# Splitting the spectrum spread between ScalarE and VectorE by PSUM bank instead of by output part, with its counts and waits

A Trainium2 kernel in raw Bass, reviewed for correctness before it was run.

## The reference

~~~python
import numpy as np
import jax
import jax.numpy as jnp
def _softmax(x, axis=-1):
    return jax.nn.softmax(x, axis=axis)
def _gelu(x):
    return jax.nn.gelu(x, approximate=True)
def _silu(x):
    return jax.nn.silu(x)
def _sigmoid(x):
    return jax.nn.sigmoid(x)
def _layernorm(x, axis=-1, eps=1e-05):
    m = jnp.mean(x, axis=axis, keepdims=True)
    v = jnp.var(x, axis=axis, keepdims=True)
    return (x - m) / jnp.sqrt(v + eps)
def _scatter_add(tgt, idx, src, axis=0):
    return tgt.at[idx].add(src)
def _segment_sum(src, seg, n):
    return jax.ops.segment_sum(src, seg, n)
kernel_name = 'mk_conv_seq_d2_conv_nhwc384_r2_1a9451'
def setup_inputs(seed: int=0):
    np.random.seed(seed)
    _w = jnp.asarray
    def _rec_inputs():
        import jax
        import jax.numpy as jnp
        _gk = jax.random.key(seed)
        x = -0.0004039 + 1 * jax.random.normal(jax.random.fold_in(_gk, 1), (8, 32, 32, 192), jnp.float32)
        return x
    x = _rec_inputs()
    def _L0_conv_setup():
        import jax, jax.numpy as jnp
        import numpy as np
        DIM = 192
        H = 32
        W = 32
        NB = 8
        BS = DIM // NB
        WF = W // 2 + 1
        EPS = 1e-05
        def _layernorm(x, g, b):
            mu = jnp.mean(x, axis=-1, keepdims=True)
            var = jnp.mean(jnp.square(x - mu), axis=-1, keepdims=True)
            return (x - mu) * jax.lax.rsqrt(var + EPS) * g + b
        key = jax.random.key(seed)
        ks = jax.random.split(key, 8)
        scale = 0.02
        x = jax.random.normal(ks[0], (8, H, W, DIM), dtype=jnp.float32)
        w1 = scale * jax.random.normal(ks[1], (H, WF, NB, BS, BS, 2), dtype=jnp.float32)
        b1 = scale * jax.random.normal(ks[2], (H, WF, NB, BS, 2), dtype=jnp.float32)
        norm1_w = jnp.ones((DIM,), jnp.float32)
        norm1_b = jnp.zeros((DIM,), jnp.float32)
        norm2_w = jnp.ones((DIM,), jnp.float32)
        norm2_b = jnp.zeros((DIM,), jnp.float32)
        lim1 = 1.0 / np.sqrt(DIM)
        lim2 = 1.0 / np.sqrt(4 * DIM)
        mlp_w1 = jax.random.uniform(ks[3], (DIM, 4 * DIM), jnp.float32, -lim1, lim1)
        mlp_b1 = jax.random.uniform(ks[4], (4 * DIM,), jnp.float32, -lim1, lim1)
        mlp_w2 = jax.random.uniform(ks[5], (4 * DIM, DIM), jnp.float32, -lim2, lim2)
        mlp_b2 = jax.random.uniform(ks[6], (DIM,), jnp.float32, -lim2, lim2)
        return {'x': x, 'w1': w1, 'b1': b1, 'norm1_w': norm1_w, 'norm1_b': norm1_b, 'norm2_w': norm2_w, 'norm2_b': norm2_b, 'mlp_w1': mlp_w1, 'mlp_b1': mlp_b1, 'mlp_w2': mlp_w2, 'mlp_b2': mlp_b2}
    _L0_conv_all = _L0_conv_setup()
    _L0_conv_in = {k: v for k, v in _L0_conv_all.items() if k in ('w1', 'b1', 'norm1_w', 'norm1_b', 'norm2_w', 'norm2_b', 'mlp_w1', 'mlp_b1', 'mlp_w2', 'mlp_b2')}
    del _L0_conv_all
    def _L1_conv_setup():
        import jax, jax.numpy as jnp
        import numpy as np
        B, H, W, C, T = (16, 32, 32, 192, 8)
        HID = int(4.0 * C)
        EPS = 1e-06
        def _ln(x, scale, bias):
            mu = jnp.mean(x, axis=-1, keepdims=True)
            var = jnp.mean(jnp.square(x - mu), axis=-1, keepdims=True)
            return (x - mu) * jax.lax.rsqrt(var + EPS) * scale + bias
        key = jax.random.key(seed)
        ks = jax.random.split(key, 8)
        w = lambda k, shape: jax.random.normal(k, shape, jnp.float32) * 0.02
        return {'x': jax.random.normal(ks[0], (B, H, W, C), jnp.float32), 'norm1_scale': jnp.ones((C,), jnp.float32), 'norm1_bias': jnp.zeros((C,), jnp.float32), 'Wu': w(ks[1], (C, C)), 'bu': jnp.zeros((C,), jnp.float32), 'Wg': w(ks[2], (C, C)), 'bg': jnp.zeros((C,), jnp.float32), 'A': w(ks[3], (C, C)), 'norm2_scale': jnp.ones((C,), jnp.float32), 'norm2_bias': jnp.zeros((C,), jnp.float32), 'mlp_w1': w(ks[4], (C, HID)), 'mlp_b1': jnp.zeros((HID,), jnp.float32), 'mlp_w2': w(ks[5], (HID, C)), 'mlp_b2': jnp.zeros((C,), jnp.float32)}
    _L1_conv_all = _L1_conv_setup()
    _L1_conv_in = {k: v for k, v in _L1_conv_all.items() if k in ('norm1_scale', 'norm1_bias', 'Wu', 'bu', 'Wg', 'bg', 'A', 'norm2_scale', 'norm2_bias', 'mlp_w1', 'mlp_b1', 'mlp_w2', 'mlp_b2')}
    del _L1_conv_all
    return {'x': x, 'L0_conv_w1': _L0_conv_in['w1'], 'L0_conv_b1': _L0_conv_in['b1'], 'L0_conv_norm1_w': _L0_conv_in['norm1_w'], 'L0_conv_norm1_b': _L0_conv_in['norm1_b'], 'L0_conv_norm2_w': _L0_conv_in['norm2_w'], 'L0_conv_norm2_b': _L0_conv_in['norm2_b'], 'L0_conv_mlp_w1': _L0_conv_in['mlp_w1'], 'L0_conv_mlp_b1': _L0_conv_in['mlp_b1'], 'L0_conv_mlp_w2': _L0_conv_in['mlp_w2'], 'L0_conv_mlp_b2': _L0_conv_in['mlp_b2'], 'L1_conv_norm1_scale': _L1_conv_in['norm1_scale'], 'L1_conv_norm1_bias': _L1_conv_in['norm1_bias'], 'L1_conv_Wu': _L1_conv_in['Wu'], 'L1_conv_bu': _L1_conv_in['bu'], 'L1_conv_Wg': _L1_conv_in['Wg'], 'L1_conv_bg': _L1_conv_in['bg'], 'L1_conv_A': _L1_conv_in['A'], 'L1_conv_norm2_scale': _L1_conv_in['norm2_scale'], 'L1_conv_norm2_bias': _L1_conv_in['norm2_bias'], 'L1_conv_mlp_w1': _L1_conv_in['mlp_w1'], 'L1_conv_mlp_b1': _L1_conv_in['mlp_b1'], 'L1_conv_mlp_w2': _L1_conv_in['mlp_w2'], 'L1_conv_mlp_b2': _L1_conv_in['mlp_b2']}
def reference(x, L0_conv_w1, L0_conv_b1, L0_conv_norm1_w, L0_conv_norm1_b, L0_conv_norm2_w, L0_conv_norm2_b, L0_conv_mlp_w1, L0_conv_mlp_b1, L0_conv_mlp_w2, L0_conv_mlp_b2, L1_conv_norm1_scale, L1_conv_norm1_bias, L1_conv_Wu, L1_conv_bu, L1_conv_Wg, L1_conv_bg, L1_conv_A, L1_conv_norm2_scale, L1_conv_norm2_bias, L1_conv_mlp_w1, L1_conv_mlp_b1, L1_conv_mlp_w2, L1_conv_mlp_b2):
    import jax
    import jax.numpy as jnp
    def _L0_conv_ref(x, w1, b1, norm1_w, norm1_b, norm2_w, norm2_b, mlp_w1, mlp_b1, mlp_w2, mlp_b2):
        import jax, jax.numpy as jnp
        import numpy as np
        DIM = 192
        H = 32
        W = 32
        NB = 8
        BS = DIM // NB
        WF = W // 2 + 1
        EPS = 1e-05
        def _layernorm(x, g, b):
            mu = jnp.mean(x, axis=-1, keepdims=True)
            var = jnp.mean(jnp.square(x - mu), axis=-1, keepdims=True)
            return (x - mu) * jax.lax.rsqrt(var + EPS) * g + b
        B, h, w, C = x.shape
        residual = x
        xn = _layernorm(x, norm1_w, norm1_b)
        xf = jnp.fft.rfft2(xn.astype(jnp.float32), axes=(1, 2), norm='ortho')
        xf = xf.reshape(B, h, w // 2 + 1, NB, BS)
        w1c = jax.lax.complex(w1[..., 0], w1[..., 1])
        b1c = jax.lax.complex(b1[..., 0], b1[..., 1])
        o1 = jnp.einsum('bhwni,hwnio->bhwno', xf, w1c) + b1c
        o1 = jax.lax.complex(jax.nn.relu(o1.real), jax.nn.relu(o1.imag))
        o1 = o1.reshape(B, h, w // 2 + 1, C)
        xs = jnp.fft.irfft2(o1, s=(h, w), axes=(1, 2), norm='ortho')
        xm = _layernorm(xs, norm2_w, norm2_b)
        hdn = jax.nn.gelu(xm @ mlp_w1 + mlp_b1, approximate=False)
        mlp_out = hdn @ mlp_w2 + mlp_b2
        return xs + residual + mlp_out
    def _L1_conv_ref(x, norm1_scale, norm1_bias, Wu, bu, Wg, bg, A, norm2_scale, norm2_bias, mlp_w1, mlp_b1, mlp_w2, mlp_b2):
        import jax, jax.numpy as jnp
        import numpy as np
        B, H, W, C, T = (16, 32, 32, 192, 8)
        HID = int(4.0 * C)
        EPS = 1e-06
        def _ln(x, scale, bias):
            mu = jnp.mean(x, axis=-1, keepdims=True)
            var = jnp.mean(jnp.square(x - mu), axis=-1, keepdims=True)
            return (x - mu) * jax.lax.rsqrt(var + EPS) * scale + bias
        xn = _ln(x, norm1_scale, norm1_bias)
        u = jnp.einsum('bhwc,cd->bhwd', xn, Wu) + bu
        g = jax.nn.sigmoid(jnp.einsum('bhwc,cd->bhwd', xn, Wg) + bg)
        def step(h, _):
            h = g * jnp.einsum('bhwc,cd->bhwd', h, A) + (1.0 - g) * u
            return (h, None)
        h_last, _ = jax.lax.scan(step, jnp.zeros_like(u), None, length=T)
        x = x + h_last
        xn2 = _ln(x, norm2_scale, norm2_bias)
        m = jax.nn.gelu(jnp.einsum('bhwc,cf->bhwf', xn2, mlp_w1) + mlp_b1)
        m = jnp.einsum('bhwf,fc->bhwc', m, mlp_w2) + mlp_b2
        return x + m
    def _gn(v, G=32, eps=1e-05):
        B_, H_, W_, C_ = v.shape
        g = v.reshape(B_, H_, W_, G, C_ // G)
        m = jnp.mean(g, axis=(1, 2, 4), keepdims=True)
        s = jnp.var(g, axis=(1, 2, 4), keepdims=True)
        return ((g - m) / jnp.sqrt(s + eps)).reshape(v.shape)
    def _ln_c(v, eps=1e-06):
        m = jnp.mean(v, axis=-1, keepdims=True)
        s = jnp.var(v, axis=-1, keepdims=True)
        return (v - m) / jnp.sqrt(s + eps)
    def _ln_t(v, eps=1e-05):
        m = jnp.mean(v, axis=-1, keepdims=True)
        s = jnp.var(v, axis=-1, keepdims=True)
        return (v - m) / jnp.sqrt(s + eps)
    def _to_tokens(v):
        B_, H_, W_, C_ = v.shape
        return v.reshape(B_, H_ * W_, C_)
    def _from_tokens(t, like):
        return t.reshape(like.shape)
    x = _L0_conv_ref(x, L0_conv_w1, L0_conv_b1, L0_conv_norm1_w, L0_conv_norm1_b, L0_conv_norm2_w, L0_conv_norm2_b, L0_conv_mlp_w1, L0_conv_mlp_b1, L0_conv_mlp_w2, L0_conv_mlp_b2)
    x = _L1_conv_ref(x, L1_conv_norm1_scale, L1_conv_norm1_bias, L1_conv_Wu, L1_conv_bu, L1_conv_Wg, L1_conv_bg, L1_conv_A, L1_conv_norm2_scale, L1_conv_norm2_bias, L1_conv_mlp_w1, L1_conv_mlp_b1, L1_conv_mlp_w2, L1_conv_mlp_b2)
    return x
_drawn_inputs = setup_inputs
def setup_inputs(seed=0):
    import zlib
    import numpy as np
    out = dict(_drawn_inputs(seed))
    spreads = {'L0_conv_norm1_w': (1.0, 0.2),
     'L0_conv_norm1_b': (0.0, 0.417),
     'L0_conv_norm2_w': (1.0, 0.2),
     'L0_conv_norm2_b': (0.0, 0.378),
     'L1_conv_norm1_scale': (1.0, 0.595),
     'L1_conv_norm1_bias': (0.0, 0.55),
     'L1_conv_bu': (0.0, 0.1),
     'L1_conv_bg': (0.0, 0.8),
     'L1_conv_norm2_scale': (1.0, 0.6),
     'L1_conv_norm2_bias': (0.0, 0.8),
     'L1_conv_mlp_b1': (0.0, 0.295),
     'L1_conv_mlp_b2': (0.0, 0.1)}
    factors = {'L0_conv_mlp_b1': 3.903, 'L0_conv_mlp_b2': 2.671, 'L1_conv_Wg': 2.778, 'L1_conv_A': 2.748}
    for name, (base, spread) in spreads.items():
        noise = np.random.default_rng([zlib.crc32(name.encode()), seed]).standard_normal(out[name].shape)
        drawn = base * np.exp(spread * noise) if base else spread * noise
        out[name] = jnp.asarray(drawn.astype(out[name].dtype))
    for name, factor in factors.items():
        out[name] = (out[name] * factor).astype(out[name].dtype)
    return out
~~~

## The kernel before

This version failed with a data race:

~~~text
PsumBankConflict: PSUM bank conflict (core 0): Activation READ(psF) and the earlier DVE READ(psF) both use PSUM bank 4, partitions 0-31, and nothing orders them: the earlier instruction is DVE instruction #220 and engine Activation is only synchronized with DVE instructions through #214. Two engines may not access one 2048-byte PSUM bank within the same 32-partition quadrant at the same time, reads included and whether or not their bytes overlap (here partitions 0-95 on DVE and 0-95 on Activation): the bank is one single-ported RAM per partition and the hardware does not arbitrate. On trn2 the NEFF runs to completion and NRT reports TRAINIUM_NC_ERROR_TYPE_PSUM_COLLISION (NRT_EXEC_COMPLETED_WITH_ERR, code 1004), a colliding read can return corrupted data and a colliding Activation or DVE write is mostly dropped; measured for every pairing of a PE write, an Activation read or write and a DVE read or write in one block, clean across quadrants and across banks. Order the two with a semaphore wait, or put them on different banks. (neuron-cc's scheduler fences such pairs, in a pass concourse does not run; Tile serializes the accesses to each PSUM bank.)
[cut]
~~~

Parts that the change does not touch are left out, as marked.

~~~python
import itertools
from contextlib import ExitStack
import numpy as np
import concourse.bass as bass
from concourse import mybir
F32 = mybir.dt.float32
F32R = mybir.dt.float32r
ALU = mybir.AluOpType
ACT = mybir.ActivationFunctionType
P = 128
B, H, W, C = 8, 32, 32, 192
WF = W // 2 + 1
NB, BS = 8, 24
HID = 4 * C
TOK = B * H * W
NT = TOK // P
TPB = NT // B
HH = P // W
HALF = C // 2
NH = NB // 2
NG = WF // 2
GT = 4
NGRP = NT // GT
LATE = 5 * TPB
GTOK = GT * P
MT = HID // P
C1 = C - P
STEPS = 8
RING = 4
EPS0, EPS1 = 1e-5, 1e-6
def dft_tables():
# ... lines 32 to 43 left out
    def order(shape, axes):
        return np.arange(P).reshape(shape).transpose(axes).reshape(-1)
    fwd_w = np.kron(eye, fw)[:, order((HH, NG, 4), (1, 0, 2))]
    inv_w = np.kron(eye, iw)[order((HH, NG, 4), (0, 2, 1))]
    spread = order((4, TPB, HH), (2, 0, 1))
    parts = order((2, 2, H), (1, 0, 2))
    halves = order((2, 2, 2, H // 2), (0, 2, 1, 3))
    fc = np.block([[co, -si], [si, co]])
    ic = np.block([[co, si], [-si, co]])
# ... lines 53 to 62 left out
    for s in range(2):
        inv_n[s, 2 * H * s:2 * H * (s + 1), H:2 * H] = ic[:, 0:H]
    inv_h = np.concatenate([m[halves][:, spread] for m in (inv_h, inv_0, inv_n[0], inv_n[1])], 1)
    return [np.ascontiguousarray(a.astype(np.float32)) for a in (fwd_w, inv_w, fwd_h[spread][:, parts], fwd_h0, inv_h)]
def block_ones():
    s = np.zeros((HALF + NH, 3, NH, B, 2 * H))
    for n in range(NH):
        s[HALF + n, 1, n] = 1
    s = s.reshape(HALF + NH, -1)
    s[0:HALF, 0:NH] = np.kron(np.eye(NH), np.ones((BS, 1)))
    return s.astype(np.float32)
def passed(eng, sem, value):
    if not isinstance(value, int) or value > 0:
        eng.wait_ge(sem, value)
def words(tile_):
    return itertools.cycle([tile_[:, k:k + 1] for k in range(tile_.shape[1])])
def held(nc, dve, scratch, sem, value):
    passed(dve, sem, value)
# ... lines 81 to 88 left out
class Shared:
    def __init__(self, nc, ctx, t):
        sb = lambda name, shape, dt=F32: ctx.enter_context(nc.sbuf_tensor(name, shape, dt))
# ... lines 92 to 97 left out
        self.sem = lambda name: ctx.enter_context(nc.semaphore(name))
# ... lines 99 to 106 left out
        self.XS = sb("XS", [P, NT, C])
        self.spectrum = sb("spectrum", [P, 3 * NH * B * 2 * H])
        self.raw = self.spectrum[:, 0:2 * HID + MT * C]
        self.x_back = [self.sem(f"x_back{r}") for r in range(RING)]
# ... lines 111 to 114 left out
    def load_vectors(self, eng):
# ... lines 116 to 123 left out
        with self.nc.allow_non_contiguous_dma(reason="vectors as columns"):
            for dst, src in loads:
                eng.dma_start(dst, src).then_inc(self.vectors_in, 16)
        return len(loads)
    def weights(self, ctx):
        sb = lambda name, shape, dt=F32: ctx.enter_context(self.nc.sbuf_tensor(name, shape, dt))
# ... lines 130 to 132 left out
    def mlp_loads(self, pre):
        t = self.t
        raw1 = self.raw[:, 0:2 * HID].rearrange("p (k f) -> p k f", k=2)
        raw2 = self.raw[:, 2 * HID:].rearrange("p (m c) -> p m c", m=MT)
        return [(raw1[:, 0, :], t[pre + "mlp_w1"][0:P]),
                (raw1[0:C1, 1, :], t[pre + "mlp_w1"][P:C]),
                (raw1[C1:P, 1, :], t[pre + "mlp_w1"][P:C]),
                (raw2, t[pre + "mlp_w2"].rearrange("(m p) c -> p m c", p=P))]
    def mlp_splits(self):
        raw1 = self.raw[:, 0:2 * HID].rearrange("p (k f) -> p k f", k=2)
        raw2 = self.raw[:, 2 * HID:].rearrange("p (m c) -> p m c", m=MT)
        return [(raw1[:, 0, :], self.w1h[:, 0, :], self.w1l[:, 0, :]),
                (raw1[:, 1, :], self.w1h[:, 1, :], self.w1l[:, 1, :]),
                (raw2, self.w2hl[:, :, 0, :], self.w2hl[:, :, 1, :])]
    def scan_loads(self):
# ... lines 148 to 151 left out
        loads += [(raw[:, A01_LOWER.start:A01_UPPER.stop], ws["A"][0:P, P:C])]
        for rows, order, diagonal in ((slice(0, C1), "UG", 0), (slice(C1, P), "GU", 1)):
            at = A11.start + C1 * diagonal
            loads += [(raw[rows, at:at + C1], ws["A"][P:C, P:C])]
            loads += [(raw[rows, UG11[diagonal].start + C1 * n:UG11[diagonal].start + C1 * (n + 1)], ws[k][P:C, P:C])
                      for n, k in enumerate(order)]
        loads += [(raw[:, UG01[0].start + C1 * n:UG01[0].start + C1 * (n + 1)], ws[k][0:P, P:C])
                  for n, k in enumerate("UGU")]
        return loads
    def scan_splits(self):
        cuts = [slice(0, SCAN_W // 2), slice(SCAN_W // 2, SCAN_W)]
        return [(self.raw[:, cut], self.wh[:, cut], self.wl[:, cut]) for cut in cuts]
W00, W10 = ({w: slice(2 * P * n + P * k, 2 * P * n + P * (k + 1)) for n, w in enumerate("UGA")} for k in range(2))
A01_UPPER, A01_LOWER = slice(6 * P, 7 * P), slice(6 * P + C1, 7 * P + C1)
A11 = slice(7 * P + C1, 8 * P + C1)
UG01 = [slice(8 * P + C1 * (k + 1), 9 * P + C1 * (k + 1)) for k in range(2)]
UG11 = [slice((9 + k) * P + 2 * C1, (10 + k) * P + 2 * C1) for k in range(2)]
SCAN_W = UG11[1].stop
def build(nc, t, out):
    with ExitStack() as ctx:
        sh = Shared(nc, ctx, t)
        F1 = nc.dram_tensor("rows_spectrum", [P, TPB, B * C], F32, kind="Internal").ap()
# ... lines 174 to 179 left out
def fourier(nc, t, sh, XS, F1):
    X = sh.X
    with ExitStack() as ctx:
        def sb(name, shape, dt=F32):
            return ctx.enter_context(nc.sbuf_tensor(name, shape, dt))
        def sem(name):
            return ctx.enter_context(nc.semaphore(name))
# ... lines 187 to 189 left out
        inv_h = sb("inv_h", [P, 4 * P])
        gamma = sb("gamma", [HALF, 2])
        beta = sb("beta", [HALF, 2])
        mask = sb("mask", [HALF, NH])
        gm = sb("gm", [HALF, 2, NH])
        ngm = sb("ngm", [HALF, 2, NH])
        dc = sb("dc", [HALF, 2, NH])
        st = sb("st", [P, TPB, 6])
        mvb = [sb(f"mvb{s}", [P, TPB, 2]) for s in range(2)]
        scratch = words(sb("scratch", [P, 16]))
        sd, rs, shift = ([sb(f"{n}{s}", [P, TPB]) for s in range(2)] for n in ("sd", "rs", "shift"))
        XT = 3
        slab = [XS[:, B * k:B * (k + 1), :] for k in range(XT + 4)]
        xt, xn, d1 = slab[0:XT], slab[XT:XT + 2], slab[XT + 2:XT + 4]
        Wt = [X[0:HALF + NH, NT // RING * r:NT // RING * (r + 1), :].rearrange("p a c -> p (a c)").rearrange(
            "p (k h o r) -> p k h o r", k=2, h=H, o=BS) for r in range(RING)]
        spectrum = [sb("spectrum0", [P, 3 * NH * B * 2 * H]), sh.spectrum]
        S = [spectrum[k][0:HALF + NH, :].rearrange("p (a n b f) -> p a n b f", a=3, n=NH, b=B) for k in range(2)]
        d2 = [sb(f"d2{k}", [P, B, C]) for k in range(2)]
        Y = [sb(f"Y{k}", [P, NH * B, 2, H // 2]) for k in range(2)]
        Z = [sb(f"Z{k}", [P, B, 2, NH, H]) for k in range(2)]
        Zn = sb("Zn", [P, B, NH, H])
        d3 = [sb(f"d3{k}", [P, B * C]) for k in range(2)]
        ps = ctx.enter_context(nc.psum_tensor("psF", [P, 8, 512], F32))
        row_table, consts, columns_in, ones_in = sem("row_table"), sem("consts"), sem("columns_in"), sem("ones_in")
        cleared, masked = sem("cleared"), sem("masked")
        x_in = [sem(f"x_in{s}") for s in range(XT)]
        stats, aggr, eps_in, rooted, recip, normed = (sem(n) for n in ("stats", "aggr", "eps_in", "rooted", "recip", "normed"))
        normed_a, rows_done, d1_done = sem("normed_a"), sem("rows_done"), sem("d1_done")
        f1_out = [sem(f"f1_out{s}") for s in range(2)]
        d2_in = [sem(f"d2_in{s}") for s in range(2)]
        w_in = [sem(f"w_in{r}") for r in range(RING)]
        hdft, spread_v, spread_a, shifted = sem("hdft"), sem("spread_v"), sem("spread_a"), sem("shifted")
        mixed, relu, turned, inv_done, d3_v, d3_a = (sem(n) for n in ("mixed", "relu", "turned", "inv_done", "d3_v", "d3_a"))
        x_v = t["x"].rearrange("b (t hh) w c -> t (hh w) b c", hh=HH)
        f1_r = F1.rearrange("(g j) t x -> g (j t) x", g=NG)
        w_v = t["L0_conv_w1"].rearrange("h k (s n) i o r -> s k (n i) h (o r)", s=2)
        b_v = t["L0_conv_b1"].rearrange("h k (s n) o r -> s k n h (o r)", s=2)
        units = [(0, 0), (0, 1), None] + [(g, s) for g in range(1, NG) for s in range(2)]
        UNITS = len(units)
        last_of = [2] + [2 * g + 2 for g in range(1, NG)]
        def operations(u, engine):
            if u in (0, 1):
                return 10 if engine == "v" else 6
            return 12 if units[u] is None else 6
        spread_by = {e: list(itertools.accumulate(operations(u, e) for u in range(UNITS))) for e in "va"}
        def col_bank(u):
            return 6 if u == 1 else 4
        block = ctx.enter_context(nc.Block())
        @block.sync
        def _(sp):
            sp.dma_start(fwd_w[:, :], t["fwd_w"]).then_inc(row_table, 16)
            with nc.allow_non_contiguous_dma(reason="vectors as columns"):
                for s in range(2):
                    for dst, name in ((gamma, "L0_conv_norm1_w"), (beta, "L0_conv_norm1_b")):
                        sp.dma_start(dst[:, s:s + 1], t[name].rearrange("(s c o) -> s c o", s=2, o=1)[s]).then_inc(columns_in, 16)
                sp.dma_start(mask[:, :], t["block_ones"][0:HALF, 0:NH]).then_inc(columns_in, 16)
            for k in range(2):
                sp.dma_start(spectrum[k][HALF:HALF + NH, :], t["block_ones"][HALF:HALF + NH, :]).then_inc(ones_in, 16)
            sp.wait_ge(x_in[XT - 1], 16)
            for u in range(UNITS):
                r = u % RING
                if u >= RING:
                    sp.wait_ge(mixed, 2 * (u - RING + 1))
                for k in range(2):
                    s, at = (k, WF - 1) if units[u] is None else (units[u][1], 2 * units[u][0] + k)
                    into = Wt[r][:, k].rearrange("p h o r -> p h (o r)")
                    sp.dma_start(into[0:HALF], w_v[s, at]).then_inc(w_in[r], 16)
                    sp.dma_start(into[HALF:HALF + NH], b_v[s, at]).then_inc(w_in[r], 16)
            def again(u):
                r = u % RING
                for k in (2 * r, 2 * r + 1):
                    sp.dma_start(X[:, B * k:B * (k + 1), :], x_v[k]).then_inc(sh.x_back[r], 16)
            for u in range(UNITS - RING, UNITS):
                sp.wait_ge(mixed, 2 * (u + 1))
                if u == UNITS - 2:
                    for dst, src in sh.mlp_loads("L0_conv_"):
                        sp.dma_start(dst, src).then_inc(sh.raw_in, 16)
                again(u)
        @block.gpsimd
        def _(pool):
            def load(k):
                if k >= XT:
# ... lines 273 to 291 left out
        def _(act):
# ... lines 293 to 295 left out
            def root(k):
                act.wait_ge(eps_in, k + 1)
                nc.scalar.activation(sd[k % 2][:, :], mvb[k % 2][:, :, 1], ACT.Sqrt).then_inc(rooted, 1)
            def normalise(k):
                s = k % 2
                act.wait_ge(recip, 2 * k + 2)
                passed(act, rows_done, 4 * (k - 1))
                for b in range(B // 2, B):
                    nc.scalar.activation(xn[s][:, b, :], xt[k % XT][:, b, :], ACT.Identity, bias=shift[s][:, b:b + 1],
                                         scale=rs[s][:, b:b + 1]).then_inc(normed_a, 1)
            def rows_out(k):
                s = k % 2
                for q in range(4):
                    act.wait_ge(rows_done, 4 * k + q + 1)
                    if q == 0:
                        passed(act, f1_out[s], 16 * (k // 2))
                    nc.scalar.activation(d1[s][:, 2 * q:2 * q + 2, :],
                                         ps[:, 4 * s + q, 0:2 * C].rearrange("p (t c) -> p t c", t=2),
                                         ACT.Copy).then_inc(d1_done, 1)
            root(0)
            for k in range(TPB):
                normalise(k)
                if k + 1 < TPB:
                    root(k + 1)
                rows_out(k)
            def spectrum_rows(g):
                act.dma_start(d2[g % 2][:, :, :].rearrange("p b c -> p (b c)"), f1_r[g]).then_inc(d2_in[g % 2], 16)
            for s in range(2):
                act.wait_ge(f1_out[s], 16 * TPB // 2)
            for g in range(2):
                spectrum_rows(g)
            act.wait_ge(masked, 5)
            def spread(u):
                act.wait_ge(hdft, u + 1)
                if u >= 2:
                    act.wait_ge(mixed, 2 * (u - 1))
                v = ps[0:HALF, col_bank(u):col_bank(u) + 2, :].rearrange("p q x -> p (q x)").rearrange(
                    "p (b r f) -> p r b f", b=B, r=2)
                halves = range(2) if units[u] is None else (None,)
                for s in halves:
                    cut, of = (slice(0, 2 * H), units[u][1]) if s is None else (slice(s * H, (s + 1) * H), s)
                    for part, n in [(0, n) for n in range(NH)] + [(2, n) for n in (2, 3)]:
                        scale = (ngm if part == 0 else gm)[:, of, n:n + 1]
                        nc.scalar.activation(S[u % 2][0:HALF, part, n, :, cut], v[:, 1, :, cut], ACT.Copy,
                                             scale=scale).then_inc(spread_a, 1)
            def rectify(u):
                if u >= 2:
                    act.wait_ge(turned, u - 1)
                for q in range(2):
                    act.wait_ge(mixed, 2 * u + q + 1)
                    nc.scalar.activation(
                        Y[u % 2][:, :, :, 8 * q:8 * q + 8].rearrange("p m r h -> p h r m"),
                        ps[:, 2 * (u % 2) + q, :].rearrange("p (h r m) -> p h r m", h=8, r=2), ACT.Relu).then_inc(relu, 1)
            def inverse_out(g, half):
                j = 2 * half + 1
                act.wait_ge(inv_done, 4 * g + j + 1)
                if g >= 2 and half == 0:
                    for k in range(TPB):
                        act.wait_ge(sh.rows_in[g % 2][k], 16 * (g // 2))
                nc.scalar.activation(d3[g % 2][:, 384 * j:384 * j + 384], ps[:, 7, 0:384], ACT.Copy).then_inc(d3_a, 1)
            spread(0)
            spread(1)
            for u in range(UNITS):
                rectify(u)
                if u + 2 < UNITS:
                    spread(u + 2)
                    for g in range(NG - 2):
                        if u + 2 == last_of[g]:
                            spectrum_rows(g + 2)
                for g in range(NG):
                    if u == last_of[g] + 1:
                        inverse_out(g, 0)
                    elif u == last_of[g] + 2:
                        inverse_out(g, 1)
            inverse_out(NG - 2, 1) if last_of[NG - 2] + 2 >= UNITS else None
            for half in range(2):
                inverse_out(NG - 1, half)
        @block.vector
        def _(dve):
            nc.vector.memset(ps[:, 0:4, :].rearrange("p q x -> p (q x)"), 0.0).then_inc(cleared, 1)
# ... lines 376 to 382 left out
                held(nc, dve, scratch, normed_a, TPB // 2 * (k - 1))
                held(nc, dve, scratch, stats, TPB * (k + 1))
                for b in range(B):
                    nc.vector.bn_aggr(mvb[s][:, b, :], st[:, b, :]).then_inc(aggr, 1)
                dve.wait_ge(aggr, TPB * (k + 1))
                nc.vector.tensor_scalar(mvb[s][:, :, 1], mvb[s][:, :, 1], EPS0, None, ALU.add).then_inc(eps_in, 1)
            def scales(k):
                s = k % 2
                dve.wait_ge(rooted, k + 1)
                nc.vector.reciprocal(rs[s][:, :], sd[s][:, :]).then_inc(recip, 1)
                dve.wait_ge(recip, 2 * k + 1)
                nc.vector.scalar_tensor_tensor(shift[s][:, :], mvb[s][:, :, 0], -1.0, rs[s][:, :], ALU.mult,
                                               ALU.mult).then_inc(recip, 1)
            def normalise(k):
                s = k % 2
                passed(dve, rows_done, 4 * (k - 1))
                for b in range(B // 2):
                    nc.vector.tensor_scalar(xn[s][:, b, :], xt[k % XT][:, b, :], mvb[s][:, b, 0:1], rs[s][:, b:b + 1],
                                            ALU.subtract, ALU.mult).then_inc(normed, 1)
            measure(0)
            for k in range(TPB):
                scales(k)
                if k + 1 < TPB:
                    measure(k + 1)
                normalise(k)
            dve.wait_ge(columns_in, 16 * 5)
            for s in range(2):
                nc.vector.tensor_scalar(gm[:, s, :], mask[:, :], gamma[:, s:s + 1], None, ALU.mult).then_inc(masked, 1)
                nc.vector.tensor_scalar(dc[:, s, :], mask[:, :], beta[:, s:s + 1], float(np.sqrt(H * W)), ALU.mult,
                                        ALU.mult).then_inc(masked, 1)
            dve.wait_ge(masked, 4)
            nc.vector.tensor_scalar(ngm[:, :, :], gm[:, :, :], -1.0, None, ALU.mult).then_inc(masked, 1)
            def spread(u):
                dve.wait_ge(hdft, u + 1)
                if u >= 2:
                    dve.wait_ge(mixed, 2 * (u - 1))
                v = ps[0:HALF, col_bank(u):col_bank(u) + 2, :].rearrange("p q x -> p (q x)").rearrange(
                    "p (b r f) -> p r b f", b=B, r=2)
                halves = range(2) if units[u] is None else (None,)
                for s in halves:
                    cut, of = (slice(0, 2 * H), units[u][1]) if s is None else (slice(s * H, (s + 1) * H), s)
                    for part, n in [(1, n) for n in range(NH)] + [(2, n) for n in (0, 1)]:
                        nc.vector.tensor_scalar(S[u % 2][0:HALF, part, n, :, cut], v[:, part - 1, :, cut], gm[:, of, n:n + 1],
                                                None, ALU.mult).then_inc(spread_v, 1)
                if u < 2:
                    dve.wait_ge(spread_v, spread_by["v"][u] - NH)
                    for n in range(NH):
                        nc.vector.tensor_scalar(S[u][0:HALF, 1, n, :, 0], S[u][0:HALF, 1, n, :, 0], dc[:, u, n:n + 1],
                                                None, ALU.add).then_inc(spread_v, 1)
            def turn(u):
                dve.wait_ge(relu, 2 * (u + 1))
                if units[u] is None:
                    into = Zn[:, :, :, :]
                else:
                    g, s = units[u]
                    passed(dve, inv_done, 4 * (g - 1))
                    into = Z[g % 2][:, :, s, :, :]
                nc.vector.transpose(into.rearrange("p b n o -> p n b o"),
                                    Y[u % 2][:, :, :, :].rearrange("p m r h -> p m (r h)")).then_inc(turned, 1)
            def inverse_out(g, half):
                j = 2 * half
                dve.wait_ge(inv_done, 4 * g + j + 1)
                if g >= 2 and half == 0:
                    for k in range(TPB):
                        dve.wait_ge(sh.rows_in[g % 2][k], 16 * (g // 2))
                nc.vector.tensor_copy(d3[g % 2][:, 384 * j:384 * j + 384], ps[:, 6, 0:384]).then_inc(d3_v, 1)
            spread(0)
            spread(1)
            for u in range(UNITS):
                turn(u)
                if u + 2 < UNITS:
                    spread(u + 2)
                for g in range(NG):
                    if u == last_of[g] + 1:
                        inverse_out(g, 0)
                    elif u == last_of[g] + 2:
                        inverse_out(g, 1)
            inverse_out(NG - 2, 1) if last_of[NG - 2] + 2 >= UNITS else None
            for half in range(2):
                inverse_out(NG - 1, half)
        @block.tensor
        def _(pe):
            pe.wait_ge(row_table, 16)
# ... lines 466 to 475 left out
            def spread_done(u):
                pe.wait_ge(spread_v, spread_by["v"][u])
                pe.wait_ge(spread_a, spread_by["a"][u])
            def columns(u):
                g = 0 if units[u] is None else units[u][0]
                pe.wait_ge(d2_in[g % 2], 16 * (g // 2 + 1))
                if u >= 2:
                    spread_done(0 if u == 2 else u - 1)
                at = col_bank(u)
                for b in range(B):
                    bank, col = at + b // 4, P * (b % 4)
                    if units[u] is None:
                        for s in range(2):
                            out = ps[0:HALF, bank, col:col + P].rearrange("p (r f) -> p r f", r=2)[:, :, H * s:H * (s + 1)]
                            mm = pe.matmul(out, d2[0][:, b, HALF * s:HALF * (s + 1)], fwd_h0[:, P:], start=True, stop=True)
                    else:
                        s = units[u][1]
                        mm = pe.matmul(ps[0:HALF, bank, col:col + P], d2[g % 2][:, b, HALF * s:HALF * (s + 1)],
                                       fwd_h0[:, 0:P] if g == 0 else fwd_h[:, :], start=True, stop=True)
                mm.then_inc(hdft, 1)
            def products(u):
# ... lines 497 to 501 left out
                for hl in range(H // 2):
                    q, col = hl // 8, 2 * NH * B * (hl % 8)
                    if hl % 8 == 0 and u >= 2:
                        pe.wait_ge(relu, 2 * (u - 2) + q + 1)
                    for part in range(2):
                        for j in range(4):
                            k, h = j // 2, H // 2 * (j % 2) + hl
                            mm = pe.matmul(ps[H * j:H * j + BS, 2 * (u % 2) + q, col:col + 2 * NH * B],
                                           Wt[r][:, k, h, :, part],
                                           S[u % 2][:, 1 - part:3 - part, :, :, k * H + h].rearrange("p a n b -> p (a n b)"),
                                           start=(part == 0), stop=(part == 1), skip_group_check=True)
                    if hl % 8 == 7:
                        mm.then_inc(mixed, 1)
            def inverse(g, half):
# ... lines 516 to 518 left out
                for j in (2 * half, 2 * half + 1):
# ... lines 520 to 522 left out
                    out = ps[:, 6 + j % 2, 0:2 * C]
                    mm = pe.matmul(out, inv_h[:, P if g == 0 else 0:2 * P if g == 0 else P], z[:, 4 * NH * j:4 * NH * (j + 1)],
                                   start=True, stop=(g > 0), skip_group_check=True)
                    if g == 0:
# ... lines 527 to 547 left out
def inverse_rows(nc, t, sh, XS):
    mv = sh.mv
    with ExitStack() as ctx:
        def sb(name, shape, dt=F32):
            return ctx.enter_context(nc.sbuf_tensor(name, shape, dt))
        def sem(name):
            return ctx.enter_context(nc.semaphore(name))
# ... lines 555 to 559 left out
        ps = ctx.enter_context(nc.psum_tensor("psI", [P, 8, 512], F32))
# ... lines 561 to 576 left out
        def _(act):
            def slab(k):
                for q in range(4):
                    at = B * k + 2 * q
                    act.wait_ge(rows_done, 4 * k + q + 1)
                    nc.scalar.activation(XS[:, at:at + 2, :],
                                         ps[:, 4 * (k % 2) + q, 0:2 * C].rearrange("p (t c) -> p t c", t=2),
                                         ACT.Copy).then_inc(xs_done, 1)
            for k in range(4):
                slab(k)
# ... lines 587 to 611 left out
def high_parts(scalar, act, splits, loaded, count, done):
    act.wait_ge(loaded, count)
    for raw, hi, lo in splits:
        scalar.activation(hi, raw, ACT.Copy).then_inc(done, 1)
def low_parts(nc, pool, splits, hi_done, lo_done):
    for n, (raw, hi, lo) in enumerate(splits):
        pool.wait_ge(hi_done, n + 1)
        nc.gpsimd.tensor_tensor(lo, raw, hi.bitcast(F32), ALU.subtract).then_inc(lo_done, 1)
def mlp(nc, t, sh, pre, wname, bname, gelu, eps, XS, out):
    X, mv, ident = sh.X, sh.mv, sh.ident
    SRC = X if XS is None else XS
# ... lines 623 to 625 left out
    with ExitStack() as ctx:
        def sb(name, shape, dt=F32):
            return ctx.enter_context(nc.sbuf_tensor(pre + name, shape, dt))
        def sem(name):
            return ctx.enter_context(nc.semaphore(pre + name))
# ... lines 631 to 636 left out
        hhi, hlo = sb("hhi", [P, MT, GTOK], F32R), sb("hlo", [P, MT, GTOK], F32R)
        part = sb("part", [P, 2, C])
        st = sb("st", [P, GT, 6])
        mvb = sb("mvb", [P, GT, 2])
        late = NT - 4 * GT if XS is None else LATE
        LT = GT
        LG = (NT - late) // LT
        st_x, mv_x = sb("st_x", [P, LT, 6]), sb("mv_x", [P, LT, 2])
        stats_x, aggr_x, filed_x = sem("stats_x"), sem("aggr_x"), sem("filed_x")
        first_tiles, late_tiles = slice(0, late), slice(late, NT)
        scratch = words(sb("scratch", [P, 16]))
        filed = sem("filed")
        ps = ctx.enter_context(nc.psum_tensor(pre + "ps", [P, 8, 512], F32))
        TB, RB, AB = 0, 2, 4
# ... lines 651 to 655 left out
        N = NGRP
        loads, splits = (sh.scan_loads(), sh.scan_splits()) if out is None else ([], [])
        zeroed = sem("zeroed")
        block = ctx.enter_context(nc.Block())
        @block.sync
        def _(sp):
            if loads:
                sp.wait_ge(zeroed, 2)
                for dst, src in loads:
                    sp.dma_start(dst, src).then_inc(loaded, 16)
            if out is not None:
                o_v = out.rearrange("b (t hh) w c -> t (hh w) b c", hh=HH)
                def store(n, tiles):
# ... lines 669 to 676 left out
        def _(pool):
# ... lines 678 to 680 left out
            def group(i):
                if XS is None:
                    pool.wait_ge(normed, GT * (i + 1))
                for k in range(GT):
                    nc.gpsimd.tensor_tensor(X[:, GT * i + k, :], X[:, GT * i + k, :], b2[:, :],
                                            ALU.add).then_inc(biased if XS is None else based, 1)
                if XS is not None:
                    pool.wait_ge(based, GT * (i + 1))
                    tiles = bass.ds(GT * i, GT)
                    nc.gpsimd.tensor_tensor(X[:, tiles, :], X[:, tiles, :], XS[:, tiles, :], ALU.add).then_inc(biased, GT)
            if XS is not None:
                for back in sh.x_back:
                    pool.wait_ge(back, 2 * 16)
# ... lines 694 to 698 left out
        def _(act):
# ... lines 700 to 704 left out
            def channels(i):
                for k in range(2):
                    act.wait_ge(tposed, 2 * i + k + 1)
                    passed(act, t_lo, 2 * (i - 1) + k + 1)
                    nc.scalar.activation(y[:, k, :], ps[:, TB + k, :], ACT.Identity, bias=bet[:, k:k + 1],
                                         scale=gam[:, k:k + 1]).then_inc(y_done, 1)
                for k, dst in enumerate((thi, tst)):
                    act.wait_ge(y_done, 2 * i + k + 1)
                    passed(act, fc1, MT * i)
                    nc.scalar.activation(dst[:, :], y[:, k, :], ACT.Copy).then_inc(t_hi, 1)
            def hidden(i, m):
                n = MT * i + m
# ... lines 717 to 720 left out
            def high(i, m):
                n = MT * i + m
                act.wait_ge(act1, n + 1)
                if m == 0:
                    passed(act, fc2, GT * i)
                nc.scalar.activation(hhi[:, m, :], hf[:, m % 3, :], ACT.Copy).then_inc(h_hi, 1)
            def group(i):
                channels(i)
# ... lines 729 to 741 left out
        def _(dve):
# ... lines 743 to 762 left out
            def normalise(i):
                passed(dve, tposed, 2 * i)
                for k in range(GT):
                    n = GT * i + k
                    for to, fr in ((slice(0, C), slice(0, C)), (slice(C, 2 * P), slice(P, C))):
                        ins = nc.vector.tensor_scalar(xn[:, k, to], SRC[:, n, fr], mv[:, n, 0:1],
                                                      rs[:, bass.ds(n, 1)], ALU.subtract, ALU.mult)
# ... lines 770 to 781 left out
            def output(i, k):
# ... lines 783 to 785 left out
                passed(dve, x_done, n - 1)
                nc.vector.tensor_tensor(part[:, k % 2, :], ps[:, AB + k, 0:C], X[:, n, :], ALU.add).then_inc(parted, 1)
                dve.wait_ge(parted, n + 1)
                nc.vector.tensor_tensor(X[:, n, :], ps[:, AB + k, C:2 * C], part[:, k % 2, :],
                                        ALU.add).then_inc(x_done, 1)
            def measure(i, k):
                if out is None:
                    n = GT * i + k
                    if k == 0:
# ... lines 795 to 797 left out
            def collect(i):
                if out is None:
                    passed(dve, filed, i)
                    held(nc, dve, scratch, stats, GT * (i + 1))
# ... lines 802 to 806 left out
            def group(i):
                head = isinstance(i, int) and i == 0
                low_channels(i)
                if not (isinstance(i, int) and i == N - 1):
# ... lines 811 to 889 left out
def gated_scan(nc, t, sh):
# ... lines 891 to 893 left out
    with ExitStack() as ctx:
        def sb(name, shape, dt=F32):
            return ctx.enter_context(nc.sbuf_tensor("sc_" + name, shape, dt))
        def sem(name):
            return ctx.enter_context(nc.semaphore("sc_" + name))
        NP = NT // (4 * GT)
        ST = 2 * GT
# ... lines 901 to 911 left out
        ps = ctx.enter_context(nc.psum_tensor("sc_ps", [P, 8, 512], F32))
# ... lines 913 to 917 left out
        Q = [{n: sem(f"{n}{c}") for n in names} for c in range(2)]
        loads, splits = sh.mlp_loads("L1_conv_"), sh.mlp_splits()
        MM = 3 * (2 + STEPS - 1)
        HL = 3 * (STEPS - 1)
        ROUNDS = [("back", 0, 0), ("back", 0, 1), ("back", 0, 2), ("turn", 1, 0), ("turn", 1, 1), ("back", 0, 3),
                  ("turn", 1, 2), ("back", 1, 0), ("back", 1, 1), ("back", 1, 2), ("back", 1, 3),
                  ("turn", 0, 0), ("turn", 0, 1), ("turn", 0, 2)]
        BRING = {(3, 0): 0, (3, 1): 1, (4, 0): 2}
        NORM0 = {(1, 0): 0, (1, 1): 1, (2, 0): 2, (2, 1): 3}
        NORM1 = {(4, 1): 0, (5, 0): 1, (5, 1): 2, (6, 0): 3}
        LAST_BANKS = [6, 7, 2, 0, 1, 5, 3, 4]
        TILES = (2, 0, 1)
        place = {j: n + 1 for n, j in enumerate(TILES)}
        SUMMED = (1, 3, STEPS - 1)
        LL = 3 + 2 * (STEPS - 2)
# ... lines 933 to 971 left out
        def _(act):
# ... lines 973 to 985 left out
            def channels(m, c, tiles=range(3)):
                for j in tiles:
                    act.wait_ge(tposed, 3 * m + j + 1)
                    passed(act, y_lo, 3 * m + j - 1)
                    nc.scalar.activation(y[:, (3 * c + j) % 2, :], ps[:, bank_of["turn", c, j], :], ACT.Identity,
                                         bias=bet[:, column(j)], scale=gam[:, column(j)]).then_inc(y_done, 1)
                    act.wait_ge(y_done, 3 * m + j + 1)
                    nc.scalar.activation(ych[c][:, j, :], y[:, (3 * c + j) % 2, :], ACT.Copy).then_inc(y_hi, 1)
            def branch(i, c, w):
                q = Q[c]
# ... lines 996 to 1008 left out
            def high(i, c, s):
                q = Q[c]
                for j in TILES:
                    if s == 0:
                        act.wait_ge(q["fixed"], 3 * i + place[j])
                        nc.scalar.activation(hi[c][:, j, :], nfix[c][:, j, :], ACT.Copy,
                                             scale=-1.0).then_inc(q["h_hi"], 1)
                    else:
                        act.wait_ge(q["h_done"], HL * i + 3 * (s - 1) + place[j])
                        if j == 2:
                            act.wait_ge(q["mm"], MM * i + 3 * (s + 2))
                        nc.scalar.activation(hi[c][:, j, :], value(c, s)[:, j, :], ACT.Copy).then_inc(q["h_hi"], 1)
            def pair(i):
                branch(i, 0, "U")
# ... lines 1023 to 1045 left out
        def _(dve):
# ... lines 1047 to 1086 left out
            def add_back(i, c, k, bank):
# ... lines 1088 to 1090 left out
                for a, b, part in ((0, P, v[:, 0:2 * P]), (P, C, v[:, 2 * P:])):
                    dst = X[:, bass.ds(m * ST, ST), a:b].rearrange("p (h j) c -> p h j c", h=2)[:, :, k]
                    nc.vector.tensor_tensor(dst, dst, part.rearrange("p (h c) -> p h c", h=2), ALU.add).then_inc(x_done, 1)
            def measure(i, n):
                if n % ST == 0:
# ... lines 1096 to 1146 left out
        def _(pe):
# ... lines 1148 to 1180 left out
            def turn_round(i, c, j):
                bank_free(i, "turn", c, j)
                turn(2 * i + 1 if c else 2 * i + 2, c, j)
            def product(c, w, h, l, high_in, low_in, midway=None, third_free=None):
                def bank(b):
                    return ps[:, 3 * c + b, :]
# ... lines 1187 to 1243 left out
            def advance(i, c, s):
                q = Q[c]
                last = isinstance(i, int) and (i, c, s) == (NP - 1, 1, STEPS - 1)
                def low_in(j):
                    if j == 0 and s > 1:
                        pe.wait_ge(q["first_lo"], (STEPS - 2) * i + s - 1)
                    else:
                        pe.wait_ge(q["h_lo"], lows(i, s - 1, j))
                product(c, "A", hi[c], lo[c], lambda j: pe.wait_ge(q["h_hi"], HL * i + 3 * (s - 1) + place[j]),
                        low_in,
                        (lambda: last_back(0)) if last else None)
# ... lines 1255 to 1283 left out
_OUT = (B, H, W, C)
def kernel(**inputs):
# ... lines 1286 to 1291 left out
    t = {k: nc.dram_tensor(f"in_{k}", a.shape, mybir.dt.from_np(a.dtype), kind="ExternalInput").ap()
         for k, a in arrays.items()}
    out = nc.dram_tensor("out_0", _OUT, F32, kind="ExternalOutput").ap()
# ... lines 1295 to 1298 left out
~~~

## The change

The two engines that copy the column transform out of PSUM used to read the same two banks at once, which the simulator refused. The spread is now divided by batch: VectorE handles batches 0 to 3 from the first bank and ScalarE batches 4 to 7 from the second. Each engine produces all three parts (negated imaginary, real, imaginary) for its own batches. The operation counts are now 3 × NH for each slot, plus NH on VectorE for u < 2, and the DC correction waits for both engines because it covers all eight batches.

~~~diff
--- before.py
+++ after.py
@@ -228,12 +228,15 @@
         units = [(0, 0), (0, 1), None] + [(g, s) for g in range(1, NG) for s in range(2)]
         UNITS = len(units)
         last_of = [2] + [2 * g + 2 for g in range(1, NG)]
         def operations(u, engine):
-            if u in (0, 1):
-                return 10 if engine == "v" else 6
-            return 12 if units[u] is None else 6
+            halves = 2 if units[u] is None else 1
+            return 3 * NH * halves + (NH if u < 2 and engine == "v" else 0)
         spread_by = {e: list(itertools.accumulate(operations(u, e) for u in range(UNITS))) for e in "va"}
+        def slots(u):
+            if units[u] is None:
+                return [(slice(H * s, H * (s + 1)), s) for s in range(2)]
+            return [(slice(0, 2 * H), units[u][1])]
         def col_bank(u):
             return 6 if u == 1 else 4
         block = ctx.enter_context(nc.Block())
         @block.sync
@@ -328,16 +331,13 @@
             def spread(u):
                 act.wait_ge(hdft, u + 1)
                 if u >= 2:
                     act.wait_ge(mixed, 2 * (u - 1))
-                v = ps[0:HALF, col_bank(u):col_bank(u) + 2, :].rearrange("p q x -> p (q x)").rearrange(
-                    "p (b r f) -> p r b f", b=B, r=2)
-                halves = range(2) if units[u] is None else (None,)
-                for s in halves:
-                    cut, of = (slice(0, 2 * H), units[u][1]) if s is None else (slice(s * H, (s + 1) * H), s)
-                    for part, n in [(0, n) for n in range(NH)] + [(2, n) for n in (2, 3)]:
+                v = ps[0:HALF, col_bank(u) + 1, :].rearrange("p (b r f) -> p r b f", b=B // 2, r=2)
+                for cut, of in slots(u):
+                    for part, n in itertools.product(range(3), range(NH)):
                         scale = (ngm if part == 0 else gm)[:, of, n:n + 1]
-                        nc.scalar.activation(S[u % 2][0:HALF, part, n, :, cut], v[:, 1, :, cut], ACT.Copy,
+                        nc.scalar.activation(S[u % 2][0:HALF, part, n, B // 2:, cut], v[:, int(part != 1), :, cut], ACT.Copy,
                                              scale=scale).then_inc(spread_a, 1)
             def rectify(u):
                 if u >= 2:
                     act.wait_ge(turned, u - 1)
@@ -415,18 +415,17 @@
             def spread(u):
                 dve.wait_ge(hdft, u + 1)
                 if u >= 2:
                     dve.wait_ge(mixed, 2 * (u - 1))
-                v = ps[0:HALF, col_bank(u):col_bank(u) + 2, :].rearrange("p q x -> p (q x)").rearrange(
-                    "p (b r f) -> p r b f", b=B, r=2)
-                halves = range(2) if units[u] is None else (None,)
-                for s in halves:
-                    cut, of = (slice(0, 2 * H), units[u][1]) if s is None else (slice(s * H, (s + 1) * H), s)
-                    for part, n in [(1, n) for n in range(NH)] + [(2, n) for n in (0, 1)]:
-                        nc.vector.tensor_scalar(S[u % 2][0:HALF, part, n, :, cut], v[:, part - 1, :, cut], gm[:, of, n:n + 1],
+                v = ps[0:HALF, col_bank(u), :].rearrange("p (b r f) -> p r b f", b=B // 2, r=2)
+                for cut, of in slots(u):
+                    for part, n in itertools.product(range(3), range(NH)):
+                        scale = (ngm if part == 0 else gm)[:, of, n:n + 1]
+                        nc.vector.tensor_scalar(S[u % 2][0:HALF, part, n, 0:B // 2, cut], v[:, int(part != 1), :, cut], scale,
                                                 None, ALU.mult).then_inc(spread_v, 1)
                 if u < 2:
                     dve.wait_ge(spread_v, spread_by["v"][u] - NH)
+                    dve.wait_ge(spread_a, spread_by["a"][u])
                     for n in range(NH):
                         nc.vector.tensor_scalar(S[u][0:HALF, 1, n, :, 0], S[u][0:HALF, 1, n, :, 0], dc[:, u, n:n + 1],
                                                 None, ALU.add).then_inc(spread_v, 1)
             def turn(u):
~~~

## The check

The check is the build for the chip, then a run in the instruction-level simulator with its race detector on. The run must end, and the outputs must be finite and agree with the reference within bounds. The ways it can end:

A. it passes
B. a data race: two accesses to the same memory (SBUF, PSUM or DRAM) that nothing orders, a PSUM bank conflict among them
C. a semaphore race: a wait that different increments can meet, or an increment or clear that is not ordered with a wait and can change what the wait sees
D. deadlock or hang: instructions wait on each other for ever, whether the build finds the cycle, the simulator stops, or the run times out
E. NaN or inf turns up in an output or on the way
F. wrong values: finite, but they differ from the reference by more than the check allows
G. a read of memory that was never written or still holds another tile's data, or an access out of bounds
H. the build refuses the kernel: no space, an operand or instruction that the hardware rules do not allow, or a check of the builder such as low-precision accumulation
I. the chip stops the program with an error

## The review, before the run

**Bank ownership.** `columns(u)` puts batch b in `at + b // 4`. VectorE reads `ps[0:HALF, col_bank(u), :]` and ScalarE reads `col_bank(u) + 1`, so the pairs are 4/5, or 6/7 for u = 1. No bank is now read by both engines inside a spread, which closes the reported conflict. `inverse_out` keeps the same split: VectorE on bank 6, ScalarE on bank 7.

**PE against the readers.** Both spreads wait `hdft >= u + 1`, which sits on the last matmul of the unit. `columns(2)` rewrites banks 4 and 5 after `spread_done(0)`. Later units wait for `spread_done(u - 1)`. `columns(1)` uses banks 6 and 7. Safe.

**Shapes and layout.** One bank is 512 = 4 × 2 × 64, so `b=B // 2, r=2` gives f = 64. Source `v[:, r, :, cut]` and target `S[..., 0:4 or 4:8, cut]` are both [96, 4, 64], or [96, 4, 32] for the unit that is `None`. `int(part != 1)` gives 1, 0, 1, the same sources as before. `ngm` goes to part 0 only. Safe.

**Counts.** `operations` gives VectorE 16, 16, 24, then 12, and ScalarE 12, 12, 24, then 12. The loops issue 3 × 4 per slot, plus four DC adds on VectorE for u < 2. The self-wait is 12 for u = 0 and 28 for u = 1. All match.

**DC add.** It reads and writes all eight batches at f = 0, half of them now written by ScalarE. The new `dve.wait_ge(spread_a, spread_by["a"][u])` waits for 12 and then 24. ScalarE's `spread(0)` and `spread(1)` need nothing from VectorE's spread, so there is no cycle.

**Reuse of S.** Both engines wait `mixed >= 2 * (u - 1)` before rewriting `S[u % 2]`. Their batch ranges are disjoint.

**Scalar operands: the least trusted place.** VectorE used to read only `gm` and `dc` here. Both are covered by `dve.wait_ge(masked, 4)`, since the four instructions of the loop over s write them. `ngm` is written by the fifth, after that wait: `nc.vector.tensor_scalar(ngm[:, :, :], gm[:, :, :], -1.0, ...).then_inc(masked, 1)`. ScalarE, its only earlier reader, has `act.wait_ge(masked, 5)`. VectorE has no wait for 5.

The new VectorE loop takes `scale = (ngm if part == 0 else gm)[:, of, n:n + 1]`, and `itertools.product(range(3), range(NH))` starts at part 0. So the first spread instruction reads `ngm[:, 0, 0:1]` as a per-partition scalar, directly behind the instruction that writes it. Only `dve.wait_ge(hdft, 1)` stands between them.

That wait does not imply `masked >= 5`. `hdft` comes from `columns(0)`, which waits for `d2_in`. ScalarE issues that DMA in `spectrum_rows(g)`, before its own wait on `masked`. The chain goes back through `f1_out`, `d1_done`, `rows_done` and `normed`, so it covers VectorE only through its last `normalise`. The later wait on `spread_v` comes after the four part-0 reads. `spread(1)` reads `ngm` too, but by then the self-wait of `spread(0)` has covered it.

Program order is not enough on this engine. The Trainium skill, "VectorE: DVE Perf Modes", says a same-engine read-after-write is not made safe by the drain, and names a [P, 1] result used as the next instruction's scalar. The kernel follows that rule elsewhere: `dve.wait_ge(recip, 2 * k + 1)`, `dve.wait_ge(aggr, ...)`, `dve.wait_ge(parted, n + 1)`, `act.wait_ge(y_done, ...)`. In a timed run the DMA round trip likely lets `ngm` land first, so the values may be right. A detector that works by ordering should still report the pair. `dve.wait_ge(masked, 5)` before the spread would close it.

**Numerics.** The products and scales are unchanged, and `gm`, `ngm` and `dc` hold the same values. No new unwritten read was found. The parts of the kernel not shown carry some residual risk.

Chances: A 16%, B 75%, C 1%, D 2%, E 1%, F 2%, G 1%, H 1%, I 1%.

Forecast: B.

## The result

The version failed with a data race.

~~~text
RaceCondition: Single-core race (core 0)
READ(ngm) without proper synchronization with prior op WRITE(ngm) which is DVE instruction #214, but this READ is only synchronized with DVE instructions through #213.
Prior Instruction I-1146 : DVE TensorScalarPtr wait:S[masked]>=4 out=[dt.float32@ngm_set:[[8, 96], [1, 8]]] in=[dt.float32@gm_set:[[8, 96], [1, 8]], -1] op0=AluOpType.mult reverse0=False op1=AluOpType.bypass reverse1=False apply_transpose=False is_tensor_scalar_addr=False is_scalar_tensor_tensor=False is_tensor_tensor_scan=False negate_second_output=False  update:S[masked]++1
Current Instruction I-1148 : DVE TensorScalarPtr wait:S[hdft]>=1 out=[dt.float32@spectrum0_set:[[6144, 96], [1, 256]]] in=[dt.float32@psF_set+2112:[[4096, 96], [128, 4], [1, 64]], dt.float32@ngm_set:[[8, 96], [1, 1]]] op0=AluOpType.mult reverse0=False op1=AluOpType.bypass reverse1=False apply_transpose=False is_tensor_scalar_addr=False is_scalar_tensor_tensor=False is_tensor_tensor_scan=False negate_second_output=False  update:S[spread_v]++1
~~~

## The repair

A later version passed the same check. Against the failing version:

~~~diff
--- before.py
+++ after.py
@@ -406,18 +406,19 @@
                     measure(k + 1)
                 normalise(k)
             dve.wait_ge(columns_in, 16 * 5)
             for s in range(2):
                 nc.vector.tensor_scalar(gm[:, s, :], mask[:, :], gamma[:, s:s + 1], None, ALU.mult).then_inc(masked, 1)
                 nc.vector.tensor_scalar(dc[:, s, :], mask[:, :], beta[:, s:s + 1], float(np.sqrt(H * W)), ALU.mult,
                                         ALU.mult).then_inc(masked, 1)
             dve.wait_ge(masked, 4)
             nc.vector.tensor_scalar(ngm[:, :, :], gm[:, :, :], -1.0, None, ALU.mult).then_inc(masked, 1)
+            dve.wait_ge(masked, 5)
             def spread(u):
                 dve.wait_ge(hdft, u + 1)
                 if u >= 2:
                     dve.wait_ge(mixed, 2 * (u - 1))
                 v = ps[0:HALF, col_bank(u), :].rearrange("p (b r f) -> p r b f", b=B // 2, r=2)
                 for cut, of in slots(u):
                     for part, n in itertools.product(range(3), range(NH)):
                         scale = (ngm if part == 0 else gm)[:, of, n:n + 1]
                         nc.vector.tensor_scalar(S[u % 2][0:HALF, part, n, 0:B // 2, cut], v[:, int(part != 1), :, cut], scale,
~~~

## Why

**The fault.** The failing version gives VectorE all three parts of the spread for batches 0 to 3. Its new loop takes its per-partition scalar as

`scale = (ngm if part == 0 else gm)[:, of, n:n + 1]`

and `itertools.product(range(3), range(NH))` starts at part 0, so the first instruction of `spread(0)` reads `ngm`. VectorE itself writes that tensor just before the spread:

`dve.wait_ge(masked, 4)`
`nc.vector.tensor_scalar(ngm[:, :, :], gm[:, :, :], -1.0, None, ALU.mult).then_inc(masked, 1)`

The loop over `s` increments `masked` four times, by `gm` and `dc` for each of two halves. The write of `ngm` is the fifth increment. The wait for 4 stands before that write and orders only the earlier four. No VectorE wait asks for 5.

In the version before, VectorE's spread took its scalars only from `gm` and `dc`. ScalarE alone read `ngm`, behind `act.wait_ge(masked, 5)`. The change gave `ngm` a second reader, and the wait did not follow it.

**How the message arises.** The prior instruction is the write of `ngm`, DVE #214, with `wait:S[masked]>=4`. The current one reads `psF_set+2112`. Bank 4 starts at 4 × 512 = 2048, and 64 more is the row r = 1. With `hdft>=1`, target offset 0 in `spectrum0` and `ngm` offset 0, this is u = 0, part 0, n = 0. It is synchronized "through #213", one short of #214. That fits a wait for 4 that covers the fourth `masked` increment.

The `hdft` wait does not close the gap. It follows PE's `columns(0)`, which waits for `d2_in`. ScalarE issues that load in `spectrum_rows(g)` before its own wait on `masked`. The detector found no path from `ngm` through that chain.

The reads for n = 1, 2 and 3 of part 0 had no wait either. After them, `dve.wait_ge(spread_v, spread_by["v"][u] - NH)` asks for 12 at u = 0 and holds VectorE until the first twelve spread instructions are complete, so the later spreads are not where this fault lies.

**The repair.** It is one line, `dve.wait_ge(masked, 5)`, between the write and the definition of `spread`. Only five increments of `masked` are shown, all on VectorE and all ahead of this wait, so the wait can always be met. It makes the read follow the completion of the write, so it cures the missing order and does not merely quiet the detector. It stands once before every spread, so it covers the reads of all units. The older wait for 4 is still needed, because `ngm` is computed from `gm`.

**What did not have to change.** The bank split, `slots`, the new `operations` and the DC wait on `spread_a` are the same in the failing and the passing version. The failing run stopped at the first VectorE spread instruction and tests almost none of them. The repaired run keeps them all and passes, so they did not need changing.

**Not settled.** No run shows whether a stale value was ever read; the failure is a report of missing order. Instruction I-1147 is not shown.

## On a chip

Harm is possible in principle: the Trainium skill, "VectorE: DVE Perf Modes", reports that on trn2 a [P, 1] result read as a scalar by the next VectorE instruction, with no semaphore between them, comes out stale. Here the read also waits on `hdft`, which follows a load of `d2` from DRAM, so the tiny `ngm` write has probably landed by then. No chip run is shown, so whether the values would be wrong is open.

## The review in hindsight

The forecast was right and named the exact pair. The deciding step was to follow each scalar operand of the moved work back to its writer and the count that covers it: `ngm` is "written by the fifth, after that wait", and "VectorE has no wait for 5." It then tested the one wait in between instead of trusting it, noting that ScalarE issues the `d2` load before its own wait on `masked`. The proposed line, `dve.wait_ge(masked, 5)` before the spread, is the repair that passed.

One step was stated more firmly than the shown code allows. The review says the `hdft` chain "goes back through `f1_out`, `d1_done`, `rows_done` and `normed`", but the instructions that increment `f1_out` and `rows_done` are in lines left out. The message agrees with the conclusion: VectorE's read was synchronized only through #213.

## What to carry to other kernels

When work moves from one engine to another, list every operand the new engine now reads, scalars and small constants included, and find the wait in that engine's own stream that covers each one's last write. A wait on the old engine does not travel with the work. The new reader may be the very engine that wrote the operand: on VectorE, program order does not make a read after a write safe, so it needs an explicit drain or a wait that cannot be met before that write is complete, here `masked` at 5 and not 4.
